# A change to a kernel

A Trainium2 kernel in Tile for eight cores. Each change is traced through the code before it is run; then its result is given, and at the end why.

## The inputs

From the reference program:

~~~python
kernel_name = 'mk_xattn_seq_d2_seqx_r2_ea539b'
~~~

The reference program's inputs, by name, type and shape, before any split over the cores:

~~~text
x: bfloat16 [4, 1024, 512]
ctx_768: bfloat16 [4, 1024, 384]
L0_xattn_Wq: bfloat16 [512, 1024]
L0_xattn_Wk: bfloat16 [384, 1024]
L0_xattn_Wv: bfloat16 [384, 1024]
L0_xattn_Wo: bfloat16 [1024, 512]
L0_xattn_bo: bfloat16 [512]
L0_xattn_gamma: bfloat16 [512]
L0_xattn_beta: bfloat16 [512]
L1_xattn_norm_w: bfloat16 [512]
L1_xattn_wq: bfloat16 [512, 512]
L1_xattn_wkv: bfloat16 [384, 1024]
L1_xattn_wout: bfloat16 [512, 512]
~~~

## The kernel

This version passes the check below.

~~~python
import ml_dtypes
import numpy as np
from collections import deque
from contextlib import ExitStack
from concourse import bass, mybir
from concourse.libnrt import PhysicalAddress, logical_to_physical_core_id
from concourse.kernels.custom_comms.operand import get_peer_info
F32 = mybir.dt.float32
BF = mybir.dt.bfloat16
ALU = mybir.AluOpType
ACTF = mybir.ActivationFunctionType
AX = mybir.AxisListType
ET = mybir.EngineType
P = 128
SHIFT = 30.0
GROUPS = [list(range(8))]
def input_shard_spec():
    return {
        "x": (("core_a", "core_b"), "hbm", None),
        "ctx_768": (("core_a", "core_b"), "hbm", None),
    }
def _rope_tables():
    inv_freq = 1.0 / 10000.0 ** (np.arange(0, 32, 2, dtype=np.float32) / 32)
    t = np.arange(1024, dtype=np.float32)
    fr = np.einsum("i,j->ij", t, inv_freq).astype(np.float32)
    c, s = np.cos(fr), np.sin(fr)
    return np.ascontiguousarray(np.concatenate([c, c, -s, s], axis=-1).astype(ml_dtypes.bfloat16))
def _phys(arm, rank):
    base = arm.logical - arm.logical % 8
    phys = logical_to_physical_core_id(base + rank, arm.node_id_4)
    return PhysicalAddress.from_phys(phys, node_id=arm.node_id_4)
def _peer(arm, sender, rank):
    return get_peer_info(sender, _phys(arm, rank))
def kernel(tc, ins, outs):
    nc = tc.nc
    out = outs[0]
    pid = nc.sync.partition_id()
    half = pid % 2
    x_d = ins["x"].rearrange("a t d -> (a t) d")
    ctx_d = ins["ctx_768"].rearrange("a t d -> (a t) d")
    rope = nc.inline_tensor(_rope_tables(), name="rope_tab")
    ident_d = nc.inline_tensor(np.eye(128).astype(ml_dtypes.bfloat16), name="ident_tab")
    with ExitStack() as es:
        sb = es.enter_context(tc.tile_pool(name="sb", bufs=1))
        wk2 = es.enter_context(tc.tile_pool(name="wk2", bufs=2))
        pP = es.enter_context(tc.tile_pool(name="pP", bufs=6))
        psS = es.enter_context(tc.psum_pool(name="psS", bufs=3))
        psA = es.enter_context(tc.psum_pool(name="psA", bufs=1))
        psM = es.enter_context(tc.psum_pool(name="psM", bufs=1))
        mhalf = sb.tile([P, 16], F32, name="mhalf")
        nc.gpsimd.memset(mhalf[:], -0.5)
        ident = sb.tile([P, P], BF, name="ident")
        gb = sb.tile([P, 8], F32, name="gb")
        gam, bet = gb[:, 0:4], gb[:, 4:8]
        nw = sb.tile([P, 4], F32, name="nw")
        bo = sb.tile([P, 512], BF, name="bo")
        x_sb = sb.tile([P, 4, 512], BF, name="x_sb")
        ctx_sb = sb.tile([P, 4, 384], BF, name="ctx_sb")
        wk_sb = sb.tile([P, 3, 1024], BF, name="wk_sb")
        wq_sb = sb.tile([P, 4, 1024], BF, name="wq_sb", tag="wq")
        wv_sb = sb.tile([P, 3, 1024], BF, name="wv_sb")
        wo_sb = sb.tile([P, 8, 512], BF, name="wo_sb")
        w1q_sb = sb.tile([P, 4, 512], BF, name="w1q_sb")
        w1kv_sb = sb.tile([P, 3, 1024], BF, name="w1kv_sb")
        w1o_sb = sb.tile([P, 4, 512], BF, name="w1o_sb")
        rtab = sb.tile([P, 4, 4, 16], BF, name="rtab")
        x_r = x_d[:, :].rearrange("(n p) d -> p n d", p=P)
        ctx_r = ctx_d[:, :].rearrange("(n p) d -> p n d", p=P)
        wk_r = ins["L0_xattn_Wk"].rearrange("(k p) n -> p k n", p=P)
        wq_r = ins["L0_xattn_Wq"].rearrange("(k p) n -> p k n", p=P)
        wv_r = ins["L0_xattn_Wv"].rearrange("(k p) n -> p k n", p=P)
        small = sb.tile([P, 12], BF, name="small")
        nc.sync.dma_start(x_sb[:, 0:2, :], x_r[:, 0:2, :])
        nc.scalar.dma_start(ident[:], ident_d[:, :])
        nc.scalar.dma_start(ctx_sb[:], ctx_r)
        with nc.allow_non_contiguous_dma(reason="small"):
            nc.sync.dma_start(small[:, 0:4], ins["L0_xattn_gamma"].rearrange("(k p) -> p k", p=P))
            nc.sync.dma_start(small[:, 4:8], ins["L0_xattn_beta"].rearrange("(k p) -> p k", p=P))
        nc.sync.dma_start(wk_sb[:, :, 0:256], wk_r[:, :, 0:256])
        nc.scalar.dma_start(wq_sb[:, :, 0:256], wq_r[:, :, 0:256])
        nc.sync.dma_start(wv_sb[:, :, 0:512], wv_r[:, :, 0:512])
        nc.sync.dma_start(wk_sb[:, :, 256:1024], wk_r[:, :, 256:1024])
        nc.sync.dma_start(wq_sb[:, :, 256:1024], wq_r[:, :, 256:1024])
        nc.sync.dma_start(x_sb[:, 2:4, :], x_r[:, 2:4, :])
        nc.sync.dma_start(wv_sb[:, :, 512:1024], wv_r[:, :, 512:1024])
        with nc.allow_non_contiguous_dma(reason="small"):
            nc.sync.dma_start(small[:, 8:12], ins["L1_xattn_norm_w"].rearrange("(k p) -> p k", p=P))
        nc.sync.dma_start(bo[:], ins["L0_xattn_bo"].rearrange("(o n) -> o n", o=1).broadcast_to([P, 512]))
        nc.sync.dma_start(rtab[:].rearrange("p n a b -> p n (a b)"),
                          rope[bass.ds(half * 512, 512), :].rearrange("(n p) c -> p n c", p=P))
        nc.sync.dma_start(w1kv_sb[:], ins["L1_xattn_wkv"].rearrange("(k p) n -> p k n", p=P))
        nc.sync.dma_start(wo_sb[:], ins["L0_xattn_Wo"].rearrange("(k p) n -> p k n", p=P))
        nc.sync.dma_start(w1q_sb[:], ins["L1_xattn_wq"].rearrange("(k p) n -> p k n", p=P))
        nc.sync.dma_start(w1o_sb[:], ins["L1_xattn_wout"].rearrange("(k p) n -> p k n", p=P))
        KN, VN = 4 * 512, 4 * 8 * 65
        ctxT = sb.tile([P, 3, 512], BF, name="ctxT")
        hT = sb.tile([P, 4, 512], BF, name="hT", tag="hT")
        KVo = [sb.tile([P, KN + VN], BF, name=f"KVo{g}") for g in range(2)]
        KVr = [sb.tile([P, KN + VN], BF, name=f"KVr{g}") for g in range(2)]
        QT = sb.tile([P, 8, 512], BF, name="QT")
        part = sb.tile([P, 8, 260], F32, name="part", tag="part")
        O = sb.tile([P, 4, 1024], BF, name="O", tag="O")
        OT = sb.tile([P, 8, 512], BF, name="OT", tag="OT")
        x1 = sb.tile([P, 4, 512], F32, name="x1")
        K1N, V1N = 4 * 512, 4 * 16 * 33
        KV1o = sb.tile([P, K1N + V1N], BF, name="KV1o")
        KV1r = sb.tile([P, K1N + V1N], BF, name="KV1r")
        Q1z = sb.tile([P, 4, 4, 2, 128], BF, name="Q1z")
        q1t = sb.tile([P, 4, 2, 512], BF, name="q1t")
        k1n = sb.tile([P, 4, 512], BF, name="k1n", tag="k1n")
        R0 = sb.tile([P, 16, 4], F32, name="R0")
        R1 = sb.tile([P, 4, 16], F32, name="R1")
        def kt_ap(t, g, p4):
            return t[g][:, p4 * 512:(p4 + 1) * 512]
        def v_ap(t, g):
            return t[g][:, KN:KN + VN].rearrange("p (k h d) -> p k h d", k=4, d=65)
        def v1_ap(t):
            return t[:, K1N:K1N + V1N].rearrange("p (k h d) -> p k h d", k=4, d=33)
        for g in range(2):
            nc.vector.memset(v_ap(KVo, g)[:, :, :, 64:65], 1.0)
        nc.vector.memset(v1_ap(KV1o)[:, :, :, 32:33], 1.0)
        def ring(name, shape, dt):
            return psS.tile(shape, dt, name=name, tag="S")
        def mbank(name, shape, dt):
            return psM.tile(shape, dt, name=name, tag="M")
        def ecopy(eng, dst, src):
            if eng == "a":
                nc.scalar.copy(dst, src)
            else:
                nc.vector.tensor_copy(dst, src)
        st = sb.tile([P, 4, 6], F32, name="st")
        mv = sb.tile([P, 4, 2], F32, name="mv")
        rstd = sb.tile([P, 4], F32, name="rstd")
        xh = sb.tile([P, 4, 512], BF, name="xh", tag="xh")
        def layernorm(b):
            for n in (2 * b, 2 * b + 1):
                nc.vector.bn_stats(st[:, n, :], x_sb[:, n, :])
                nc.vector.bn_aggr(mv[:, n, :], st[:, n, :])
            sl = slice(2 * b, 2 * b + 2)
            nc.vector.tensor_scalar(rstd[:, sl], mv[:, sl, 1], 1e-5, None, ALU.add)
            nc.gpsimd.tensor_tensor(rstd[:, sl], rstd[:, sl], mhalf[:, 0:2], ALU.pow)
            for n in (2 * b, 2 * b + 1):
                nc.vector.tensor_scalar(xh[:, n, :], x_sb[:, n, :], mv[:, n, 0:1], rstd[:, n:n + 1],
                                        ALU.subtract, ALU.mult)
        man = tc.manual_schedule(engines={ET.PE, ET.Activation, ET.DVE, ET.Pool})
        man.__enter__()
        layernorm(0)
        nc.gpsimd.tensor_copy(gb[:], small[:, 0:8])
        CYC = 0.52
        def t_ctx():
            pa = ring("tp", [P, 1024], BF)
            pb = ring("tp", [P, 512], BF)
            for k in range(3):
                for n in range(4):
                    t, c = (pa, k * 4 + n) if k < 2 else (pb, n)
                    nc.tensor.transpose(t[:, c * P:(c + 1) * P], ctx_sb[:, n, k * P:(k + 1) * P], ident[:])
            nc.scalar.copy(ctxT[:, 0:2, :].rearrange("p k c -> p (k c)"), pa[:])
            return lambda: nc.vector.tensor_copy(ctxT[:, 2, :], pb[:])
        def t_h(b, al=mbank):
            ps = al("tp", [P, 1024], BF)
            for k in range(4):
                for n in range(2):
                    nc.tensor.transpose(ps[:, (k * 2 + n) * P:(k * 2 + n + 1) * P],
                                        xh[:, 2 * b + n, k * P:(k + 1) * P], ident[:])
            for k in range(4):
                nc.vector.tensor_scalar(hT[:, k, b * 256:(b + 1) * 256], ps[:, k * 256:(k + 1) * 256],
                                        gam[:, k:k + 1], bet[:, k:k + 1], ALU.mult, ALU.add)
            yield CYC
        def q_proj(b, p0, np_, e, al=mbank):
            ps = al("qp", [P, np_, 256], F32)
            for i in range(np_):
                p = p0 + i
                for k in range(4):
                    nc.tensor.matmul(ps[:, i, :], lhsT=wq_sb[:, k, p * P:(p + 1) * P],
                                     rhs=hT[:, k, b * 256:(b + 1) * 256], start=(k == 0), stop=(k == 3))
                if i < np_ - 1:
                    yield CYC
            ecopy(e, QT[:, p0:p0 + np_, b * 256:(b + 1) * 256], ps[:])
            yield CYC
        def k_proj(p0, np_, e, al=mbank):
            ps = al("kp", [P, np_, 512], F32)
            for i in range(np_):
                p = p0 + i
                for k in range(3):
                    nc.tensor.matmul(ps[:, i, :], lhsT=wk_sb[:, k, p * P:(p + 1) * P],
                                     rhs=ctxT[:, k, :], start=(k == 0), stop=(k == 2))
                if i < np_ - 1:
                    yield 0.8
            o = (p0 % 4) * 512
            ecopy(e, KVo[p0 // 4][:, o:o + 512 * np_], ps[:].rearrange("p a c -> p (a c)"))
            yield 0.8
        def v_proj(kt0, g, e):
            ps = ring("vp", [P, 2, 512], F32)
            for i in range(2):
                kt = kt0 + i
                for k in range(3):
                    nc.tensor.matmul(ps[:, i, :], lhsT=ctxT[:, k, kt * P:(kt + 1) * P],
                                     rhs=wv_sb[:, k, g * 512:(g + 1) * 512], start=(k == 0), stop=(k == 2))
                if i == 0:
                    yield 0.8
            ecopy(e, v_ap(KVo, g)[:, kt0:kt0 + 2, :, 0:64], ps[:].rearrange("p a (h d) -> p a h d", d=64))
            yield 0.8
        def ot_tr(b, g):
            ps = mbank("otp", [P, 4, 256], BF)
            for i in range(4):
                p = 4 * g + i
                for n in range(2):
                    nc.tensor.transpose(ps[:, i, n * P:(n + 1) * P], O[:, 2 * b + n, p * P:(p + 1) * P], ident[:])
            nc.vector.tensor_copy(OT[:, 4 * g:4 * g + 4, b * 256:(b + 1) * 256], ps[:])
            yield CYC
        rst = sb.tile([P, 4, 6], F32, name="rst")
        rmv = sb.tile([P, 4, 2], F32, name="rmv")
        rr = sb.tile([P, 4], F32, name="rr")
        xn = sb.tile([P, 4, 512], BF, name="xn", tag="xh")
        xnT = sb.tile([P, 4, 512], BF, name="xnT")
        def wo_proj(q):
            ps = mbank("wo", [P, 512], F32)
            for p in range(8):
                nc.tensor.matmul(ps[:], lhsT=OT[:, p, q * P:(q + 1) * P], rhs=wo_sb[:, p, :],
                                 start=(p == 0), stop=(p == 7))
                if p % 2 and p < 7:
                    yield CYC
            nc.vector.scalar_tensor_tensor(x1[:, q, :], ps[:], 0.125, x1[:, q, :], ALU.mult, ALU.add)
            def post():
                nc.vector.bn_stats(rst[:, q, :], x1[:, q, :])
                nc.vector.bn_aggr(rmv[:, q, :], rst[:, q, :])
                yield
                nc.vector.scalar_tensor_tensor(rr[:, q:q + 1], rmv[:, q, 0:1], rmv[:, q, 0:1], rmv[:, q, 1:2],
                                               ALU.mult, ALU.add)
                nc.vector.tensor_scalar(rr[:, q:q + 1], rr[:, q:q + 1], 1e-5, None, ALU.add)
                nc.gpsimd.tensor_tensor(rr[:, q:q + 1], rr[:, q:q + 1], mhalf[:, 0:1], ALU.pow)
                yield
                nc.vector.tensor_scalar(xn[:, q, :], x1[:, q, :], rr[:, q:q + 1], None, ALU.mult)
            vq.append(post())
            yield CYC
        def xn_tr(q):
            flush()
            ps = mbank("tp", [P, 512], BF)
            for k in range(4):
                nc.tensor.transpose(ps[:, k * P:(k + 1) * P], xn[:, q, k * P:(k + 1) * P], ident[:])
            nc.vector.tensor_copy(xnT[:, :, q * P:(q + 1) * P], ps[:].rearrange("p (k c) -> p k c", k=4))
            yield CYC / 2
        vq = deque()
        def flush():
            while vq:
                for _ in vq.popleft():
                    pass
        def rope_norm(raw, tab, write, qscale):
            t1 = wk2.tile([P, 512], BF, name="t1", tag="t1")
            t2 = wk2.tile([P, 512], BF, name="t2", tag="t2")
            ss = wk2.tile([P, 16], F32, name="ss", tag="ss")
            rnb = wk2.tile([P, 16], BF, name="rnb", tag="rnb")
            r4 = raw[:].rearrange("p (h a d) -> p h a d", a=2, d=16)
            o4 = t2[:].rearrange("p (h a d) -> p h a d", a=2, d=16)
            cosb = tab[:, 0:2, :].rearrange("p a d -> p (a d)").unsqueeze(1).broadcast_to([P, 16, 32])
            nsb = tab[:, 2, :].unsqueeze(1).broadcast_to([P, 16, 16])
            psb = tab[:, 3, :].unsqueeze(1).broadcast_to([P, 16, 16])
            nc.vector.tensor_tensor(t1[:].rearrange("p (h d) -> p h d", d=32),
                                    raw[:].rearrange("p (h d) -> p h d", d=32), cosb, ALU.mult)
            nc.vector.tensor_tensor(o4[:, :, 0, :], r4[:, :, 1, :], nsb, ALU.mult)
            nc.vector.tensor_tensor(o4[:, :, 1, :], r4[:, :, 0, :], psb, ALU.mult)
            yield
            nc.vector.tensor_tensor(t1[:], t1[:], t2[:], ALU.add)
            nc.vector.tensor_tensor(t2[:], t1[:], t1[:], ALU.mult)
            yield
            nc.vector.tensor_reduce(ss[:], t2[:].rearrange("p (h d) -> p h d", d=32), AX.X, ALU.add)
            nc.vector.tensor_scalar(ss[:], ss[:], 1e-24, qscale, ALU.max, ALU.mult)
            nc.gpsimd.tensor_tensor(rnb[:], ss[:], mhalf[:], ALU.pow)
            yield
            yield
            yield
            write(t1, rnb)
        def k1_proj(kt, e):
            ps = mbank("k1p", [P, 512], F32)
            for k in range(3):
                nc.tensor.matmul(ps[:], lhsT=ctxT[:, k, kt * P:(kt + 1) * P], rhs=w1kv_sb[:, k, 0:512],
                                 start=(k == 0), stop=(k == 2))
            def wr(t1, rnb):
                nc.vector.tensor_tensor(k1n[:, kt, :].rearrange("p (h d) -> p h d", d=32),
                                        t1[:].rearrange("p (h d) -> p h d", d=32),
                                        rnb[:].unsqueeze(2).broadcast_to([P, 16, 32]), ALU.mult)
            kv = wk2.tile([P, 512], BF, name="raw", tag="raw")
            ecopy(e, kv[:], ps[:])
            vq.append(rope_norm(kv, rtab[:, kt], wr, 1.0))
            yield 0.8
        def v1_proj(kt, e):
            ps = mbank("v1p", [P, 512], F32)
            for k in range(3):
                nc.tensor.matmul(ps[:], lhsT=ctxT[:, k, kt * P:(kt + 1) * P], rhs=w1kv_sb[:, k, 512:1024],
                                 start=(k == 0), stop=(k == 2))
            ecopy(e, v1_ap(KV1o)[:, kt, :, 0:32], ps[:].rearrange("p (h d) -> p h d", d=32))
            yield 0.8
        def k1_tr(g):
            flush()
            ps = mbank("k1t", [P, 1024], BF)
            for i in range(2):
                t = 2 * g + i
                for j in range(4):
                    nc.tensor.transpose(ps[:, (i * 4 + j) * P:(i * 4 + j + 1) * P],
                                        k1n[:, j, t * P:(t + 1) * P], ident[:])
            nc.vector.tensor_copy(KV1o[:, g * 1024:(g + 1) * 1024], ps[:])
            yield CYC
        def q1_proj(q):
            ps = mbank("q1p", [P, 512], F32)
            for k in range(4):
                nc.tensor.matmul(ps[:], lhsT=xnT[:, k, q * P:(q + 1) * P], rhs=w1q_sb[:, k, :],
                                 start=(k == 0), stop=(k == 3))
                if k == 1:
                    yield CYC
            def wr(t1, rnb):
                for par in range(2):
                    nc.vector.tensor_tensor(
                        q1t[:, q, par, :].rearrange("p (h a d) -> p h a d", a=2, d=32)[:, :, par, :],
                        t1[:].rearrange("p (h a d) -> p h a d", a=2, d=32)[:, :, par, :],
                        rnb[:].rearrange("p (h a) -> p h a", a=2)[:, :, par].unsqueeze(2).broadcast_to([P, 8, 32]),
                        ALU.mult)
            raw = wk2.tile([P, 512], BF, name="raw", tag="raw")
            nc.vector.tensor_copy(raw[:], ps[:])
            vq.append(rope_norm(raw, rtab[:, q], wr, 1.0 / 32.0))
            yield CYC
        def q1_tr(q):
            flush()
            ps = mbank("q1tp", [P, 1024], BF)
            for i in range(8):
                t, par = i // 2, i % 2
                nc.tensor.transpose(ps[:, i * P:(i + 1) * P], q1t[:, q, par, t * P:(t + 1) * P], ident[:])
            nc.vector.tensor_copy(Q1z[:, q].rearrange("p t a c -> p (t a c)"), ps[:])
            yield CYC
        O1 = sb.tile([P, 4, 512], BF, name="O1", tag="k1n")
        O1T = sb.tile([P, 4, 512], BF, name="O1T")
        yb = sb.tile([P, 4, 512], BF, name="yb")
        evs = {}
        def o1_tr(q):
            ps = mbank("o1t", [P, 512], BF)
            for k in range(4):
                nc.tensor.transpose(ps[:, k * P:(k + 1) * P], O1[:, q, k * P:(k + 1) * P], ident[:])
            nc.vector.tensor_copy(O1T[:, :, q * P:(q + 1) * P], ps[:].rearrange("p (k c) -> p k c", k=4))
            yield CYC / 2
        def w1o_proj(q):
            ps = mbank("w1o", [P, 512], F32)
            for k in range(4):
                nc.tensor.matmul(ps[:], lhsT=O1T[:, k, q * P:(q + 1) * P], rhs=w1o_sb[:, k, :],
                                 start=(k == 0), stop=(k == 3))
                if k == 1:
                    yield CYC
            nc.vector.tensor_tensor(yb[:, q, :], ps[:], x1[:, q, :], ALU.add)
            yield CYC
        o5 = out.rearrange("b (h n p) d -> (b h) n p d", h=2, p=P)
        evs = {}
        def out_buf(q):
            evs[q] = sb.tile([P, 7, 512], BF, name=f"ev{q}", tag=("wq", "part", "OT", "O")[q])
            nc.vector.memset(evs[q][:], 0.0)
        def send_out(q):
            ev = evs[q]
            nc.sync.dma_start(o5[0, q, :, :], yb[:, q, :])
            with tc.collective(replica_groups=GROUPS, shared_outs=[ev[:]], sems=1, stream=f"out{q}") as cc:
                for arm in tc.SwitchCoreId([ET.Pool], n=128):
                    r = arm.logical % 8
                    if r:
                        pr = _peer(arm, arm.pa, 0)
                        cc.remote_dma(ev[:, r - 1, :], yb[:, q, :], remote_sem=cc.sems[0], pid=pr.peer_pid,
                                      routing_id=pr.peer_routing_id, dma_engine_mask=pr.peer_dma_mask)
                    else:
                        cc.wait_entry_barrier(synchronizes=[])
                        inc = sum(bin(_peer(arm, _phys(arm, k), 0).peer_dma_mask).count("1") for k in range(1, 8))
                        cc.wait_inc(cc.sems[0], inc, acquire=[ev[:]])
            nc.sync.dma_start(o5[1:8, q, :, :].rearrange("r p d -> p r d"), ev[:])
        def pair_send(pieces, name):
            with tc.collective(replica_groups=GROUPS, shared_outs=[d[:] for d, _ in pieces],
                               sems=len(pieces), stream=name) as cc:
                for arm in tc.SwitchCoreId([ET.Pool], n=128):
                    pr = _peer(arm, arm.pa, (arm.logical % 8) ^ 1)
                    for (d, s), sem in zip(pieces, cc.sems):
                        cc.remote_dma(d[:], s[:], remote_sem=sem, pid=pr.peer_pid, routing_id=pr.peer_routing_id,
                                      dma_engine_mask=pr.peer_dma_mask)
                        cc.wait_inc(sem, bin(pr.peer_dma_mask).count("1"), acquire=[d[:]])
        def send_kv(g):
            pair_send([(KVr[g], KVo[g])], f"kv{g}")
        def send_kv1():
            pair_send([(KV1r, KV1o)], "l1")
        chunks = []
        for p in range(8):
            for kp in range(2):
                chunks.append(("A", 0, p, kp))
        for p in range(8):
            for kp in range(2, 4):
                chunks.append(("B", 0, p, kp))
        for p in range(8):
            for kp in range(4):
                chunks.append(("C", 1, p, kp))
        for q in range(4):
            for tp in range(2):
                for kt in range(8):
                    chunks.append(("D", q, tp, kt))
        n = len(chunks)
        st_S, st_P, acc = {}, {}, {}
        def src0(kt):
            return (KVo, kt) if kt < 4 else (KVr, kt - 4)
        def S(i):
            kind, b, u, kk = chunks[i]
            s = psS.tile([P, 2, 512], F32, name="S", tag="S")
            if kind != "D":
                for j in range(2):
                    T, kt = src0(2 * kk + j)
                    for h in range(2):
                        r = slice(64 * h, 64 * h + 64)
                        nc.tensor.matmul(s[:, h, j * 256:(j + 1) * 256],
                                         lhsT=kt_ap(T, u // 4, u % 4)[r, kt * P:(kt + 1) * P],
                                         rhs=QT[r, u, b * 256:(b + 1) * 256], start=True, stop=True,
                                         skip_group_check=True)
            else:
                T, kt = (KV1o, kk) if kk < 4 else (KV1r, kk - 4)
                for h in range(2):
                    r = slice(64 * h, 64 * h + 64)
                    for tt in range(2):
                        c = (2 * u + tt) * 512 + kt * P
                        nc.tensor.matmul(s[:, h, tt * 256:(tt + 1) * 256], lhsT=T[r, c:c + P],
                                         rhs=Q1z[r, b, 2 * u + tt].rearrange("p a c -> p (a c)"),
                                         start=True, stop=True, skip_group_check=True)
            st_S[i] = s
        def E(i):
            kind = chunks[i][0]
            pt = pP.tile([P, 2, 512], BF, name="Pt", tag="Pt")
            nc.scalar.activation(pt[:], st_S.pop(i)[:], ACTF.Exp, bias=(0.0 if kind == "D" else -SHIFT))
            st_P[i] = pt
        def A(i):
            kind, b, u, kk = chunks[i]
            pt = st_P.pop(i)
            if kind != "D":
                first, last = kk == (2 if kind == "B" else 0), kk == (1 if kind == "A" else 3)
                if first:
                    acc[0] = psA.tile([P, 512], F32, name="acc", tag="acc")
                a = acc[0]
                for j in range(2):
                    T, kt = src0(2 * kk + j)
                    for h in range(2):
                        for q in range(2):
                            o = (h * 2 + q) * 65
                            nc.tensor.matmul(a[:, o:o + 65],
                                             lhsT=pt[:, h, j * 256 + q * P:j * 256 + (q + 1) * P],
                                             rhs=v_ap(T, u // 4)[:, kt, 2 * (u % 4) + h, :],
                                             start=(first and j == 0 and h == 0 and q == 0),
                                             stop=(last and j == 1), skip_group_check=True)
                if last:
                    if kind == "A":
                        nc.vector.tensor_copy(part[:, u, :], a[:, 0:260])
                        return
                    t = a
                    if kind == "B":
                        t = wk2.tile([P, 260], F32, name="tot", tag="tot")
                        nc.vector.tensor_tensor(t[:], a[:, 0:260], part[:, u, :], ALU.add)
                    tv = t[:, 0:260].rearrange("p (h q d) -> p h q d", h=2, d=65)
                    rc = R0[:, 2 * u:2 * u + 2, 2 * b:2 * b + 2]
                    nc.vector.reciprocal(rc, tv[:, :, :, 64])
                    nc.vector.tensor_tensor(
                        O[:, 2 * b:2 * b + 2, u * P:(u + 1) * P].rearrange("p q (h d) -> p h q d", h=2),
                        tv[:, :, :, 0:64], rc.unsqueeze(3).broadcast_to([P, 2, 2, 64]), ALU.mult)
            else:
                if kk == 0:
                    acc[0] = psA.tile([P, 512], F32, name="acc", tag="acc")
                a = acc[0]
                T, kt = (KV1o, kk) if kk < 4 else (KV1r, kk - 4)
                for i in range(8):
                    tt, h, par = i // 4, (i // 2) % 2, i % 2
                    c = tt * 256 + par * P
                    nc.tensor.matmul(a[:, i * 33:(i + 1) * 33], lhsT=pt[:, h, c:c + P],
                                     rhs=v1_ap(T)[:, kt, 8 * u + i, :],
                                     start=(kk == 0 and i == 0), stop=(kk == 7), skip_group_check=True)
                if kk == 7:
                    tv = a[:, 0:264].rearrange("p (h d) -> p h d", d=33)
                    rc = R1[:, b, 8 * u:8 * u + 8]
                    nc.vector.reciprocal(rc, tv[:, :, 32])
                    nc.vector.tensor_tensor(
                        O1[:, b, u * 256:(u + 1) * 256].rearrange("p (h d) -> p h d", d=32),
                        tv[:, :, 0:32], rc.unsqueeze(2).broadcast_to([P, 8, 32]), ALU.mult)
        def late_prep():
            nc.gpsimd.tensor_copy(nw[:], small[:, 8:12])
            nc.gpsimd.memset(q1t[:], 0.0)
            for n in range(4):
                nc.gpsimd.tensor_tensor(x1[:, n, :], x_sb[:, n, :], bo[:], ALU.add)
            for k in range(4):
                nc.gpsimd.tensor_scalar(w1q_sb[:, k, :], w1q_sb[:, k, :], nw[:, k:k + 1], 0.0, ALU.mult, ALU.add)
        def run(g):
            for _ in g:
                pass
        ctx_rest = t_ctx()
        run(t_h(0))
        ctx_rest()
        run(k_proj(0, 1, "a"))
        run(q_proj(0, 0, 1, "v", ring))
        run(v_proj(0, 0, "a"))
        S(0)
        E(0)
        S(1)
        E(1)
        run(k_proj(1, 1, "v"))
        run(q_proj(0, 1, 1, "v", ring))
        tasks = []
        def add(r, d, fn, *a):
            tasks.append((r, d, fn, a))
        add(0, 0, v_proj, 2, 0, "v")
        for p in range(2, 8):
            add(0, p - 2, k_proj, p, 1, "a")
            if p % 2 == 0:
                add(0, p - 2, q_proj, 0, p, 2, "v")
            if p == 2:
                add(1, 1, layernorm, 1)
            if p == 4:
                add(2, 4, v_proj, 0, 1, "a")
                add(2, 4, send_kv, 0)
                add(2, 4, v_proj, 2, 1, "v")
                add(3, 4, late_prep)
        add(6, 6, send_kv, 1)
        add(7, 9, t_h, 1)
        add(8, 13, k1_proj, 0, "v")
        add(8, 13, v1_proj, 0, "a")
        add(8, 13, q_proj, 1, 0, 2, "a")
        add(10, 14, k1_proj, 1, "v")
        add(10, 14, v1_proj, 1, "a")
        add(12, 15, k1_proj, 2, "v")
        add(12, 15, v1_proj, 2, "a")
        add(14, 17, k1_proj, 3, "v")
        add(14, 17, v1_proj, 3, "a")
        add(14, 17, q_proj, 1, 2, 2, "a")
        add(17, 19, ot_tr, 0, 0)
        add(17, 19, ot_tr, 0, 1)
        add(18, 20, wo_proj, 0)
        add(20, 21, q_proj, 1, 4, 2, "a")
        add(21, 22, k1_tr, 0)
        add(21, 22, k1_tr, 1)
        add(21, 22, send_kv1)
        add(22, 24, xn_tr, 0)
        add(22, 25, q_proj, 1, 6, 2, "a")
        add(23, 25, q1_proj, 0)
        add(24, 29, wo_proj, 1)
        add(28, 29, q1_tr, 0)
        add(30, 31, xn_tr, 1)
        add(31, 33, q1_proj, 1)
        add(33, 35, ot_tr, 1, 0)
        add(33, 35, ot_tr, 1, 1)
        add(35, 37, q1_tr, 1)
        add(36, 44, wo_proj, 2)
        add(38, 44, out_buf, 0)
        add(40, 44, xn_tr, 2)
        add(41, 44, o1_tr, 0)
        add(42, 44, q1_proj, 2)
        add(42, 44, w1o_proj, 0)
        add(42, 44, out_buf, 1)
        add(43, 44, send_out, 0)
        add(45, 46, q1_tr, 2)
        add(46, 51, wo_proj, 3)
        add(49, 51, xn_tr, 3)
        add(50, 52, o1_tr, 1)
        add(51, 52, q1_proj, 3)
        add(51, 53, w1o_proj, 1)
        add(51, 53, send_out, 1)
        add(54, 54, q1_tr, 3)
        add(55, 56, out_buf, 2)
        add(56, 57, out_buf, 3)
        add(58, 60, o1_tr, 2)
        add(58, 61, w1o_proj, 2)
        add(58, 62, send_out, 2)
        for i in range(len(tasks) - 2, -1, -1):
            r, d, fn, a = tasks[i]
            tasks[i] = (r, min(d, tasks[i + 1][1]), fn, a)
        todo = deque(tasks)
        cur = [None, 0]
        def bg(m, budget):
            while budget > 0 or (cur[0] and cur[1] <= m) or (not cur[0] and todo and todo[0][1] <= m):
                if cur[0] is None:
                    if not todo or (todo[0][0] > m and todo[0][1] > m):
                        break
                    _, d, fn, a = todo.popleft()
                    g = fn(*a)
                    if g is None:
                        continue
                    cur[:] = [g, d]
                c = next(cur[0], None)
                if c is None:
                    cur[0] = None
                else:
                    budget -= c
            for g in list(vq)[:2]:
                if next(g, 0) == 0:
                    vq.remove(g)
        nper = n // 2
        for m in range(nper):
            for j in (2 * m + 2, 2 * m + 3):
                if j < n:
                    S(j)
                    E(j)
            w = 1.05 if m < 31 else 0.53
            bg(m, w / 2)
            for j in (2 * m, 2 * m + 1):
                A(j)
            bg(m, w / 2)
        bg(nper, 99)
        assert not todo and cur[0] is None
        run(o1_tr(3))
        run(w1o_proj(3))
        send_out(3)
        man.__exit__(None, None, None)
~~~

## The check

Each version is built for the chip and then run in the instruction-level simulator with its race detector on. The run must end, and the outputs must be finite and agree with the reference within bounds. A version can fail by a data race, a semaphore race, a deadlock, NaN or inf, wrong values, a read of memory that it has not written, or a refusal by the build. The simulator fills memory that was never written with NaN and refuses most reads of bytes that still belong to an earlier tile. Tile gives a tile its slot at its first write; tiles of one tag take their slots in the order in which the code first writes them, while other ready work may be reordered; a deadlock over slots is found when the kernel is built.

## Change 1, to the kernel above

~~~diff
--- before.py
+++ after.py
@@ -144,9 +144,13 @@
                                         ALU.subtract, ALU.mult)
         man = tc.manual_schedule(engines={ET.PE, ET.Activation, ET.DVE, ET.Pool})
         man.__enter__()
+        warm = sb.tile([P, 512], BF, name="warm", tag="raw0")
+        nc.vector.memset(warm[:], 0.0)
+        wps = ring("warm", [P, 512], F32)
+        for _ in range(9):
+            nc.tensor.matmul(wps[:], lhsT=warm[:, 0:P], rhs=warm[:], start=True, stop=True)
         layernorm(0)
         nc.gpsimd.tensor_copy(gb[:], small[:, 0:8])
-        CYC = 0.52
         def t_ctx():
             pa = ring("tp", [P, 1024], BF)
             pb = ring("tp", [P, 512], BF)
@@ -155,17 +159,30 @@
                     t, c = (pa, k * 4 + n) if k < 2 else (pb, n)
                     nc.tensor.transpose(t[:, c * P:(c + 1) * P], ctx_sb[:, n, k * P:(k + 1) * P], ident[:])
             nc.scalar.copy(ctxT[:, 0:2, :].rearrange("p k c -> p (k c)"), pa[:])
-            return lambda: nc.vector.tensor_copy(ctxT[:, 2, :], pb[:])
-        def t_h(b, al=mbank):
-            ps = al("tp", [P, 1024], BF)
+            nc.scalar.copy(ctxT[:, 2, :], pb[:])
+        def h_evac(b, k, src, e):
+            o = hT[:, k, b * 256:(b + 1) * 256]
+            if e == "a":
+                nc.scalar.activation(o, src, ACTF.Identity, bias=bet[:, k:k + 1], scale=gam[:, k:k + 1])
+            else:
+                nc.vector.tensor_scalar(o, src, gam[:, k:k + 1], bet[:, k:k + 1], ALU.mult, ALU.add)
+        def t_h0():
+            ps = [ring("tp", [P, 512], BF) for _ in range(2)]
+            for n in range(2):
+                for k in range(4):
+                    nc.tensor.transpose(ps[k % 2][:, (k // 2) * 256 + n * P:(k // 2) * 256 + (n + 1) * P],
+                                        xh[:, n, k * P:(k + 1) * P], ident[:])
+            for k in range(4):
+                h_evac(0, k, ps[k % 2][:, (k // 2) * 256:(k // 2 + 1) * 256], "va"[k % 2])
+        def t_h1():
+            ps = mbank("tp", [P, 1024], BF)
             for k in range(4):
                 for n in range(2):
                     nc.tensor.transpose(ps[:, (k * 2 + n) * P:(k * 2 + n + 1) * P],
-                                        xh[:, 2 * b + n, k * P:(k + 1) * P], ident[:])
-            for k in range(4):
-                nc.vector.tensor_scalar(hT[:, k, b * 256:(b + 1) * 256], ps[:, k * 256:(k + 1) * 256],
-                                        gam[:, k:k + 1], bet[:, k:k + 1], ALU.mult, ALU.add)
-            yield CYC
+                                        xh[:, 2 + n, k * P:(k + 1) * P], ident[:])
+            for k in range(4):
+                h_evac(1, k, ps[:, k * 256:(k + 1) * 256], "v")
+            yield 0
         def q_proj(b, p0, np_, e, al=mbank):
             ps = al("qp", [P, np_, 256], F32)
             for i in range(np_):
@@ -174,9 +191,9 @@
                     nc.tensor.matmul(ps[:, i, :], lhsT=wq_sb[:, k, p * P:(p + 1) * P],
                                      rhs=hT[:, k, b * 256:(b + 1) * 256], start=(k == 0), stop=(k == 3))
                 if i < np_ - 1:
-                    yield CYC
+                    yield 1
             ecopy(e, QT[:, p0:p0 + np_, b * 256:(b + 1) * 256], ps[:])
-            yield CYC
+            yield 0
         def k_proj(p0, np_, e, al=mbank):
             ps = al("kp", [P, np_, 512], F32)
             for i in range(np_):
@@ -185,10 +202,10 @@
                     nc.tensor.matmul(ps[:, i, :], lhsT=wk_sb[:, k, p * P:(p + 1) * P],
                                      rhs=ctxT[:, k, :], start=(k == 0), stop=(k == 2))
                 if i < np_ - 1:
-                    yield 0.8
+                    yield 1
             o = (p0 % 4) * 512
             ecopy(e, KVo[p0 // 4][:, o:o + 512 * np_], ps[:].rearrange("p a c -> p (a c)"))
-            yield 0.8
+            yield 0
         def v_proj(kt0, g, e):
             ps = ring("vp", [P, 2, 512], F32)
             for i in range(2):
@@ -196,10 +213,8 @@
                 for k in range(3):
                     nc.tensor.matmul(ps[:, i, :], lhsT=ctxT[:, k, kt * P:(kt + 1) * P],
                                      rhs=wv_sb[:, k, g * 512:(g + 1) * 512], start=(k == 0), stop=(k == 2))
-                if i == 0:
-                    yield 0.8
             ecopy(e, v_ap(KVo, g)[:, kt0:kt0 + 2, :, 0:64], ps[:].rearrange("p a (h d) -> p a h d", d=64))
-            yield 0.8
+            yield 0
         def ot_tr(b, g):
             ps = mbank("otp", [P, 4, 256], BF)
             for i in range(4):
@@ -207,7 +222,7 @@
                 for n in range(2):
                     nc.tensor.transpose(ps[:, i, n * P:(n + 1) * P], O[:, 2 * b + n, p * P:(p + 1) * P], ident[:])
             nc.vector.tensor_copy(OT[:, 4 * g:4 * g + 4, b * 256:(b + 1) * 256], ps[:])
-            yield CYC
+            yield 0
         rst = sb.tile([P, 4, 6], F32, name="rst")
         rmv = sb.tile([P, 4, 2], F32, name="rmv")
         rr = sb.tile([P, 4], F32, name="rr")
@@ -219,7 +234,7 @@
                 nc.tensor.matmul(ps[:], lhsT=OT[:, p, q * P:(q + 1) * P], rhs=wo_sb[:, p, :],
                                  start=(p == 0), stop=(p == 7))
                 if p % 2 and p < 7:
-                    yield CYC
+                    yield 1
             nc.vector.scalar_tensor_tensor(x1[:, q, :], ps[:], 0.125, x1[:, q, :], ALU.mult, ALU.add)
             def post():
                 nc.vector.bn_stats(rst[:, q, :], x1[:, q, :])
@@ -232,19 +247,14 @@
                 yield
                 nc.vector.tensor_scalar(xn[:, q, :], x1[:, q, :], rr[:, q:q + 1], None, ALU.mult)
             vq.append(post())
-            yield CYC
+            yield 0
         def xn_tr(q):
-            flush()
             ps = mbank("tp", [P, 512], BF)
             for k in range(4):
                 nc.tensor.transpose(ps[:, k * P:(k + 1) * P], xn[:, q, k * P:(k + 1) * P], ident[:])
             nc.vector.tensor_copy(xnT[:, :, q * P:(q + 1) * P], ps[:].rearrange("p (k c) -> p k c", k=4))
-            yield CYC / 2
+            yield 0
         vq = deque()
-        def flush():
-            while vq:
-                for _ in vq.popleft():
-                    pass
         def rope_norm(raw, tab, write, qscale):
             t1 = wk2.tile([P, 512], BF, name="t1", tag="t1")
             t2 = wk2.tile([P, 512], BF, name="t2", tag="t2")
@@ -282,31 +292,27 @@
             kv = wk2.tile([P, 512], BF, name="raw", tag="raw")
             ecopy(e, kv[:], ps[:])
             vq.append(rope_norm(kv, rtab[:, kt], wr, 1.0))
-            yield 0.8
+            yield 0
         def v1_proj(kt, e):
             ps = mbank("v1p", [P, 512], F32)
             for k in range(3):
                 nc.tensor.matmul(ps[:], lhsT=ctxT[:, k, kt * P:(kt + 1) * P], rhs=w1kv_sb[:, k, 512:1024],
                                  start=(k == 0), stop=(k == 2))
             ecopy(e, v1_ap(KV1o)[:, kt, :, 0:32], ps[:].rearrange("p (h d) -> p h d", d=32))
-            yield 0.8
-        def k1_tr(g):
-            flush()
-            ps = mbank("k1t", [P, 1024], BF)
-            for i in range(2):
-                t = 2 * g + i
-                for j in range(4):
-                    nc.tensor.transpose(ps[:, (i * 4 + j) * P:(i * 4 + j + 1) * P],
-                                        k1n[:, j, t * P:(t + 1) * P], ident[:])
-            nc.vector.tensor_copy(KV1o[:, g * 1024:(g + 1) * 1024], ps[:])
-            yield CYC
+            yield 0
+        def k1_tr(kt):
+            ps = mbank("k1t", [P, 4, P], BF)
+            for t in range(4):
+                nc.tensor.transpose(ps[:, t, :], k1n[:, kt, t * P:(t + 1) * P], ident[:])
+            nc.vector.tensor_copy(KV1o[:, 0:K1N].rearrange("p (t c) -> p t c", t=4)[:, :, kt * P:(kt + 1) * P], ps[:])
+            yield 0
         def q1_proj(q):
             ps = mbank("q1p", [P, 512], F32)
             for k in range(4):
                 nc.tensor.matmul(ps[:], lhsT=xnT[:, k, q * P:(q + 1) * P], rhs=w1q_sb[:, k, :],
                                  start=(k == 0), stop=(k == 3))
                 if k == 1:
-                    yield CYC
+                    yield 1
             def wr(t1, rnb):
                 for par in range(2):
                     nc.vector.tensor_tensor(
@@ -317,15 +323,14 @@
             raw = wk2.tile([P, 512], BF, name="raw", tag="raw")
             nc.vector.tensor_copy(raw[:], ps[:])
             vq.append(rope_norm(raw, rtab[:, q], wr, 1.0 / 32.0))
-            yield CYC
+            yield 0
         def q1_tr(q):
-            flush()
             ps = mbank("q1tp", [P, 1024], BF)
             for i in range(8):
                 t, par = i // 2, i % 2
                 nc.tensor.transpose(ps[:, i * P:(i + 1) * P], q1t[:, q, par, t * P:(t + 1) * P], ident[:])
             nc.vector.tensor_copy(Q1z[:, q].rearrange("p t a c -> p (t a c)"), ps[:])
-            yield CYC
+            yield 0
         O1 = sb.tile([P, 4, 512], BF, name="O1", tag="k1n")
         O1T = sb.tile([P, 4, 512], BF, name="O1T")
         yb = sb.tile([P, 4, 512], BF, name="yb")
@@ -335,16 +340,16 @@
             for k in range(4):
                 nc.tensor.transpose(ps[:, k * P:(k + 1) * P], O1[:, q, k * P:(k + 1) * P], ident[:])
             nc.vector.tensor_copy(O1T[:, :, q * P:(q + 1) * P], ps[:].rearrange("p (k c) -> p k c", k=4))
-            yield CYC / 2
+            yield 0
         def w1o_proj(q):
             ps = mbank("w1o", [P, 512], F32)
             for k in range(4):
                 nc.tensor.matmul(ps[:], lhsT=O1T[:, k, q * P:(q + 1) * P], rhs=w1o_sb[:, k, :],
                                  start=(k == 0), stop=(k == 3))
                 if k == 1:
-                    yield CYC
+                    yield 1
             nc.vector.tensor_tensor(yb[:, q, :], ps[:], x1[:, q, :], ALU.add)
-            yield CYC
+            yield 0
         o5 = out.rearrange("b (h n p) d -> (b h) n p d", h=2, p=P)
         evs = {}
         def out_buf(q):
@@ -473,129 +478,120 @@
                     nc.vector.tensor_tensor(
                         O1[:, b, u * 256:(u + 1) * 256].rearrange("p (h d) -> p h d", d=32),
                         tv[:, :, 0:32], rc.unsqueeze(2).broadcast_to([P, 8, 32]), ALU.mult)
-        def late_prep():
+        def run(g):
+            if g is not None:
+                for _ in g:
+                    pass
+        def x1_init(q):
+            nc.gpsimd.tensor_tensor(x1[:, q, :], x_sb[:, q, :], bo[:], ALU.add)
+        def w1q_scale(k):
+            nc.gpsimd.tensor_scalar(w1q_sb[:, k, :], w1q_sb[:, k, :], nw[:, k:k + 1], 0.0, ALU.mult, ALU.add)
+        def q1t_zero():
             nc.gpsimd.tensor_copy(nw[:], small[:, 8:12])
             nc.gpsimd.memset(q1t[:], 0.0)
-            for n in range(4):
-                nc.gpsimd.tensor_tensor(x1[:, n, :], x_sb[:, n, :], bo[:], ALU.add)
-            for k in range(4):
-                nc.gpsimd.tensor_scalar(w1q_sb[:, k, :], w1q_sb[:, k, :], nw[:, k:k + 1], 0.0, ALU.mult, ALU.add)
-        def run(g):
-            for _ in g:
-                pass
-        ctx_rest = t_ctx()
-        run(t_h(0))
-        ctx_rest()
+        slots = {}
+        def at(slot, fn, *a, step=1):
+            slots.setdefault(slot, []).append((fn, a, step))
+        at(0, v_proj, 2, 0, "v")
+        at(0, k_proj, 2, 1, "a")
+        at(1, q_proj, 0, 2, 2, "v", step=0)
+        at(1, layernorm, 1)
+        at(2, k_proj, 3, 1, "a")
+        at(3, v_proj, 0, 1, "v")
+        at(3, q1t_zero)
+        at(4, k_proj, 4, 1, "a")
+        at(5, q_proj, 0, 4, 2, "v", step=0)
+        at(5, send_kv, 0)
+        at(6, k_proj, 5, 1, "a")
+        at(7, v_proj, 2, 1, "v")
+        at(8, k_proj, 6, 1, "a")
+        at(9, q_proj, 0, 6, 2, "v", step=0)
+        at(10, k_proj, 7, 1, "a")
+        at(11, t_h1)
+        at(12, k1_proj, 0, "v")
+        at(12, send_kv, 1)
+        at(13, v1_proj, 0, "a")
+        at(14, q_proj, 1, 0, 2, "a")
+        for i in range(1, 4):
+            at(8 + 8 * i, k1_proj, i, "v") if i > 1 else at(17, k1_proj, i, "v")
+            at(9 + 8 * i, v1_proj, i, "a") if i > 1 else at(18, v1_proj, i, "a")
+            at(12 + 8 * i if i > 1 else 20, q_proj, 1, 2 * i, 2, "a")
+            at(8 + 2 * i, x1_init, i)
+        at(9, x1_init, 0)
+        for k in range(4):
+            at(20 + 2 * k, w1q_scale, k)
+            at((22, 26, 34, 42)[k], k1_tr, k)
+        at(43, send_kv1)
+        at(27, ot_tr, 0, 0)
+        at(33, ot_tr, 0, 1)
+        at(38, wo_proj, 0)
+        at(44, wo_proj, 1)
+        at(48, xn_tr, 0)
+        at(49, q1_proj, 0)
+        at(51, xn_tr, 1)
+        at(52, q1_proj, 1)
+        at(57, ot_tr, 1, 0)
+        at(59, q1_tr, 0)
+        at(62, q1_tr, 1)
+        at(65, ot_tr, 1, 1)
+        at(66, wo_proj, 2, step=2)
+        at(74, wo_proj, 3, step=2)
+        at(81, xn_tr, 2)
+        at(82, q1_proj, 2, step=2)
+        at(83, out_buf, 0)
+        at(85, o1_tr, 0)
+        at(86, w1o_proj, 0, step=2)
+        at(89, send_out, 0)
+        at(89, xn_tr, 3)
+        at(92, q1_tr, 2)
+        at(93, q1_proj, 3, step=2)
+        at(94, out_buf, 1)
+        at(98, o1_tr, 1)
+        at(100, w1o_proj, 1, step=2)
+        at(103, send_out, 1)
+        at(104, q1_tr, 3)
+        at(106, out_buf, 2)
+        at(108, out_buf, 3)
+        at(114, o1_tr, 2)
+        at(116, w1o_proj, 2, step=2)
+        at(119, send_out, 2)
+        run_q = deque()
+        def bg(slot):
+            run_q.extend([fn, a, step, slot] for fn, a, step in slots.pop(slot, ()))
+            while run_q and run_q[0][3] <= slot:
+                it = run_q[0]
+                if it[0] is not None:
+                    it[1], it[0] = it[0](*it[1]), None
+                while it[1] is not None and next(it[1], 0):
+                    if it[2]:
+                        it[3] = slot + it[2]
+                        break
+                else:
+                    run_q.popleft()
+            if vq and next(vq[0], 0) == 0:
+                vq.popleft()
+        t_ctx()
+        t_h0()
         run(k_proj(0, 1, "a"))
         run(q_proj(0, 0, 1, "v", ring))
-        run(v_proj(0, 0, "a"))
         S(0)
         E(0)
         S(1)
         E(1)
-        run(k_proj(1, 1, "v"))
+        run(k_proj(1, 1, "a"))
         run(q_proj(0, 1, 1, "v", ring))
-        tasks = []
-        def add(r, d, fn, *a):
-            tasks.append((r, d, fn, a))
-        add(0, 0, v_proj, 2, 0, "v")
-        for p in range(2, 8):
-            add(0, p - 2, k_proj, p, 1, "a")
-            if p % 2 == 0:
-                add(0, p - 2, q_proj, 0, p, 2, "v")
-            if p == 2:
-                add(1, 1, layernorm, 1)
-            if p == 4:
-                add(2, 4, v_proj, 0, 1, "a")
-                add(2, 4, send_kv, 0)
-                add(2, 4, v_proj, 2, 1, "v")
-                add(3, 4, late_prep)
-        add(6, 6, send_kv, 1)
-        add(7, 9, t_h, 1)
-        add(8, 13, k1_proj, 0, "v")
-        add(8, 13, v1_proj, 0, "a")
-        add(8, 13, q_proj, 1, 0, 2, "a")
-        add(10, 14, k1_proj, 1, "v")
-        add(10, 14, v1_proj, 1, "a")
-        add(12, 15, k1_proj, 2, "v")
-        add(12, 15, v1_proj, 2, "a")
-        add(14, 17, k1_proj, 3, "v")
-        add(14, 17, v1_proj, 3, "a")
-        add(14, 17, q_proj, 1, 2, 2, "a")
-        add(17, 19, ot_tr, 0, 0)
-        add(17, 19, ot_tr, 0, 1)
-        add(18, 20, wo_proj, 0)
-        add(20, 21, q_proj, 1, 4, 2, "a")
-        add(21, 22, k1_tr, 0)
-        add(21, 22, k1_tr, 1)
-        add(21, 22, send_kv1)
-        add(22, 24, xn_tr, 0)
-        add(22, 25, q_proj, 1, 6, 2, "a")
-        add(23, 25, q1_proj, 0)
-        add(24, 29, wo_proj, 1)
-        add(28, 29, q1_tr, 0)
-        add(30, 31, xn_tr, 1)
-        add(31, 33, q1_proj, 1)
-        add(33, 35, ot_tr, 1, 0)
-        add(33, 35, ot_tr, 1, 1)
-        add(35, 37, q1_tr, 1)
-        add(36, 44, wo_proj, 2)
-        add(38, 44, out_buf, 0)
-        add(40, 44, xn_tr, 2)
-        add(41, 44, o1_tr, 0)
-        add(42, 44, q1_proj, 2)
-        add(42, 44, w1o_proj, 0)
-        add(42, 44, out_buf, 1)
-        add(43, 44, send_out, 0)
-        add(45, 46, q1_tr, 2)
-        add(46, 51, wo_proj, 3)
-        add(49, 51, xn_tr, 3)
-        add(50, 52, o1_tr, 1)
-        add(51, 52, q1_proj, 3)
-        add(51, 53, w1o_proj, 1)
-        add(51, 53, send_out, 1)
-        add(54, 54, q1_tr, 3)
-        add(55, 56, out_buf, 2)
-        add(56, 57, out_buf, 3)
-        add(58, 60, o1_tr, 2)
-        add(58, 61, w1o_proj, 2)
-        add(58, 62, send_out, 2)
-        for i in range(len(tasks) - 2, -1, -1):
-            r, d, fn, a = tasks[i]
-            tasks[i] = (r, min(d, tasks[i + 1][1]), fn, a)
-        todo = deque(tasks)
-        cur = [None, 0]
-        def bg(m, budget):
-            while budget > 0 or (cur[0] and cur[1] <= m) or (not cur[0] and todo and todo[0][1] <= m):
-                if cur[0] is None:
-                    if not todo or (todo[0][0] > m and todo[0][1] > m):
-                        break
-                    _, d, fn, a = todo.popleft()
-                    g = fn(*a)
-                    if g is None:
-                        continue
-                    cur[:] = [g, d]
-                c = next(cur[0], None)
-                if c is None:
-                    cur[0] = None
-                else:
-                    budget -= c
-            for g in list(vq)[:2]:
-                if next(g, 0) == 0:
-                    vq.remove(g)
+        run(v_proj(0, 0, "v"))
         nper = n // 2
         for m in range(nper):
             for j in (2 * m + 2, 2 * m + 3):
                 if j < n:
                     S(j)
                     E(j)
-            w = 1.05 if m < 31 else 0.53
-            bg(m, w / 2)
+            bg(2 * m)
             for j in (2 * m, 2 * m + 1):
                 A(j)
-            bg(m, w / 2)
-        bg(nper, 99)
-        assert not todo and cur[0] is None
+            bg(2 * m + 1)
+        assert not slots and not run_q and not vq
         run(o1_tr(3))
         run(w1o_proj(3))
         send_out(3)
~~~

### Trace

1. Hunks in order.
 - Warm-up: a new `warm` tile ([P,512] BF, pool `sb`, tag "raw0"), a ring tile `wps`, nine matmuls; `CYC` deleted.
 - `t_ctx`: `pb` is now evacuated by ScalarE at once.
 - `t_h` is split into `h_evac`, `t_h0` (two ring tiles) and `t_h1` (mbank).
 - Yields become 1 or 0; `v_proj` has no mid yield.
 - `flush` is removed from `xn_tr`, `k1_tr`, `q1_tr`; `k1_tr` now handles one kt.
 - `late_prep` is split into `x1_init`, `w1q_scale`, `q1t_zero`.
 - Task list and budget are replaced by fixed slots and `run_q`; the start order changes.

2. Names. Every `yield CYC` in `q_proj`, `ot_tr`, `wo_proj`, `xn_tr`, `k1_tr`, `q1_proj`, `q1_tr`, `o1_tr` and `w1o_proj` is replaced. `ctx_rest`, `flush` and `late_prep` have no callers left. `ring` is defined above the warm-up. No dangling name.

3. SBUF space, since `warm` adds 1024 bytes per partition. Small items plus `bo`: 1408. Inputs and weights through `small`: 52128. `ctxT`, `hT`: 59296. `KVo`, `KVr` (4 × 8256): 92320. `QT`, `part`, `O`, `OT`, `x1`: 133408. `KV1o`, `KV1r` (8320 each): 150048. `Q1z`, `q1t`, `k1n`: 170528. Statistics, `R0`, `R1`, `xh`: 175456. `xnT`, `O1T`, `yb`: 187744. `wk2`: 8448, giving 196192. `pP`: 12288, giving 208480. `warm`: 209504. The Trainium skill's SBUF page leaves about 208 KiB, so about 3,300 bytes remain.

4. PSUM. Tag "S" has 3 slots of two banks, plus one bank each for `psA` and `psM`: 8. `wps` is one bank inside an S slot. The warm matmuls read a memset tile and nobody reads `wps`, so it is released after its last matmul.

5. Can the ring deadlock at the start? First writes run `wps`, `pa`, `pb`, ps0, ps1, q_proj 0, S(0), S(1), q_proj 1, v_proj. ps0 needs `wps` released, which is earlier on PE. ps1 needs the copy of `pa`, first on ScalarE. q_proj 0 needs the copy of `pb`, second on ScalarE and ahead of any `h_evac`. Each later tile likewise waits only on instructions earlier in program order, so no cycle forms.

6. `t_h0` layout: k lands in `ps[k % 2]`, columns `(k // 2) * 256 + n * P`; the evacuation reads `(k // 2) * 256` for 256 columns. k=3 uses ps1, 256 to 511, on both sides. ps0 is read only by VectorE and ps1 only by ScalarE, so the two readers use different tiles. ScalarE's `Identity` with scale `gam` and bias `bet` gives the same affine; both are [P,1] fp32 from `gb`, and the Trainium skill's ScalarE page allows pointer scale and bias and PSUM input.

7. The scheduler `bg`. On a yield of 1 with step 1 the entry gets `slot + 1` and stays at the head, blocking later work; with step 0 the loop continues; a yield of 0 ends the loop and pops it. Every instruction precedes the 0. Non-generators give None and pop. The blocking head also means no second mbank tile is opened while `wo_proj` or `q_proj` holds the single M bank.

8. First chunks. S(2p) is emitted at m = p−1, before `bg(2p-2)`. For p=2 that is before slot 2: `k_proj` 2 at slot 0 and `q_proj(0,2,2)` whole at slot 1. p=4, before slot 6: slots 4 and 5. p=6, before slot 10: slots 8 and 9. p=7, before slot 12: slot 10. A(1) needs kt 2 and 3: `v_proj(2,0)` runs in `bg(0)`. A(8), after `bg(8)`, needs group 1: slots 3 and 7. `send_kv` 0 at 5 follows k 3 (slot 2); `send_kv` 1 at 12 follows k 7 (slot 10).

9. With `flush` gone, does `k1_tr` read `k1n` before its write? `rope_norm` takes six `next` calls, one per slot, only on `vq[0]`. k1_proj 0 at slot 12: done 17. 1 at 17: starts 18, done 23. 2 at 24: done 29. 3 at 32: done 37. `k1_tr` sits at 22, 26, 34, 42. `v1_proj` runs at 13, 18, 25, 33. `send_kv1` at 43 follows all of these.

10. `k1_tr` target: the view `(t c)` with t=4 puts t at `t*512 + kt*P`, equal to `c = (2*u+tt)*512 + kt*P` in S. Same layout as before.

11. Middle trips. O for u=3 is complete before slot 23 and for u=7 before 31; `ot_tr` is at 27 and 33. `wo_proj` 0 runs 38 to 41, its post takes 41 to 43; `wo_proj` 1 ends at 47, post 47 to 49. `xn_tr` 0 at 48, 1 at 51. `q1_proj` 0 ends at 50, rope 50 to 55; `q1_proj` 1 ends at 53, rope 56 to 61. `q1_tr` at 59 and 62: the tightest gap is 61 against 62, and still in order. S(64) is before slot 62 and uses Q1z 0; S(80) is before 78. `x1_init` at 9, 10, 12, 14, `q1t_zero` at 3 and `w1q_scale` by 26 precede their readers.

12. Late trips. C for u=7 ends before slot 63; `ot_tr(1,1)` at 65. `wo_proj` 2 ends at 72, post to 74; `wo_proj` 3 ends at 80, post to 82. `xn_tr` 2 at 81, 3 at 89. `q1_proj` 2 ends at 84, rope 84 to 89, `q1_tr` at 92, S(96) before 94. `q1_proj` 3 ends at 95, rope to 100, `q1_tr` at 104, S(112) before 110. O1 for q=0, 1, 2 ends before slots 79, 95, 111; `o1_tr` at 85, 98, 114. `w1o_proj` ends at 88, 102, 118; sends at 89, 103, 119. Last slot visited is 127, so the closing assert holds.

13. Shared tags. `xn` (43) follows the last `xh` read (11). O1 (first write after slot 70) follows `k1n`'s last read (42). ev0 (84) follows `wq` (37); ev1 (95) follows `part` (about 31); ev2 (106) follows `OT` (80); ev3 (108) follows `O` (65). None is reclaimed early.

14. Pool order: `send_kv` 0, `send_kv` 1, `send_kv1`, then outputs, identical on all cores; in `pair_send` each core's `cc.remote_dma` precedes its own `cc.wait_inc`. Semaphores and collective bodies are unchanged.

15. Forecast: no fault is found on the printed lines. The riskiest new access is `q1_tr` 1 at slot 62 reading `q1t`, closed by the rope write that `bg` emits through `next(vq[0], 0)` at slot 61. The version should pass.

Verdict before the run: it passes the check (chance of passing: 88 in 100).

### Result

The version passed the check.

## Why change 1 passed

A near version deadlocked:

~~~text
concourse.bass_interp.DeadlockException: Deadlock detected!
Tile qp_1696 (needed by I-1697, InstMatmult from kernel.py::192) is waiting for a slot of tag 'M' of pool 'psM' (bufs=1); all of that tag's slots are held by wo_1677.
If the tiles on a line above must be live at the same time, raise bufs= for their tag or give some of them another tag.
Core 0, ins I-1698, InstMatmult from kernel.py::192 deadlocked waiting for instruction I-1697, InstMatmult from kernel.py::192 to start in instruction I-1698
Core 0, ins I-1699, InstMatmult from kernel.py::192 deadlocked waiting for instruction I-1698, InstMatmult from kernel.py::192 to start in instruction I-1699
[cut]
~~~

From that version to this one (the hunks that bear on the fault; 16 others are left out):

~~~diff
--- before.py
+++ after.py
@@ -193,7 +192,7 @@
                                      rhs=hT[:, k, b * 256:(b + 1) * 256], start=(k == 0), stop=(k == 3))
                 if i < np_ - 1:
-                    yield CYC
+                    yield 1
             ecopy(e, QT[:, p0:p0 + np_, b * 256:(b + 1) * 256], ps[:])
-            yield CYC
+            yield 0
         def k_proj(p0, np_, e, al=mbank):
             ps = al("kp", [P, np_, 512], F32)
@@ -236,5 +235,5 @@
                                  start=(p == 0), stop=(p == 7))
                 if p % 2 and p < 7:
-                    yield CYC
+                    yield 1
             nc.vector.scalar_tensor_tensor(x1[:, q, :], ps[:], 0.125, x1[:, q, :], ALU.mult, ALU.add)
             def post():
@@ -526,5 +525,5 @@
         at(27, ot_tr, 0, 0)
         at(33, ot_tr, 0, 1)
-        at(35, wo_proj, 0)
+        at(38, wo_proj, 0)
         at(44, wo_proj, 1)
         at(48, xn_tr, 0)
@@ -557,19 +556,17 @@
         at(116, w1o_proj, 2, step=2)
         at(119, send_out, 2)
-        run_q = []
+        run_q = deque()
         def bg(slot):
-            for fn, a, step in slots.pop(slot, ()):
-                g = fn(*a)
-                if g is not None:
-                    run_q.append([g, slot, step])
-            for it in list(run_q):
-                if it[1] > slot:
-                    continue
-                while next(it[0], None) is not None:
+            run_q.extend([fn, a, step, slot] for fn, a, step in slots.pop(slot, ()))
+            while run_q and run_q[0][3] <= slot:
+                it = run_q[0]
+                if it[0] is not None:
+                    it[1], it[0] = it[0](*it[1]), None
+                while it[1] is not None and next(it[1], 0):
                     if it[2]:
-                        it[1] = slot + it[2]
+                        it[3] = slot + it[2]
                         break
                 else:
-                    run_q.remove(it)
+                    run_q.popleft()
             if vq and next(vq[0], 0) == 0:
                 vq.popleft()
~~~

The easiest place to break is the single bank of `psM`: `wo_proj`, `q_proj`, `k_proj` and the transposes share tag "M", and `wo_proj` spreads its eight matmuls over several slots. The near version's `bg` advanced every entry of `run_q` independently. `at(35, wo_proj, 0)` was still open when the loop's `q_proj` for `i=3`, at slot 36, opened its own M tile. Under the manual schedule that matmul stood on PE ahead of the remaining `wo` matmuls, and the slot is freed only after those and the evacuation. The message says exactly this: `qp_1696` waits for tag 'M', held by `wo_1677`.

Of the edits between them, two bear on this pair. `at(38, wo_proj, 0)` starts after that `q_proj` ends at 37 and finishes at 41, before `k1_tr` 3 at 42. In the new `bg`, `while run_q and run_q[0][3] <= slot` advances only the head, and `run_q.popleft()` comes only after a generator's last instruction, so no later task opens an M tile in between. The move alone would clear this pair, and the new `bg` alone would delay the `q_proj`; neither alone was run. The deciding rule, slots held until the tile's last use with one buffer, comes from the message and `bufs=1`.

On a chip. No chip run of this version is shown, and a pass in the simulator leaves that open.

The trace in hindsight. The forecast was right. Step 7 decided it: the blocking head means no second M tile opens while `wo_proj` or `q_proj` holds the bank, the hazard the near version met. Its final step named `q1_tr` 1 as riskiest instead; recounted, rope 56 to 61 against 62 holds. Step 11 has a false number: "`x1_init` at 9, 10, 12, 14". At slot 14 `q_proj` heads the queue and yields 1, so `x1_init` 3 is emitted in slot 15, still long before `wo_proj` 3. The byte total of step 3 (209504, about 3,300 left) and the slot counts of steps 8, 9 and 12 recount correctly. The pass settles, for the check, that the tiles fit and that the start order of the ring does not deadlock; it does not show the exact byte total.

To carry over. When hand-scheduled generators share a one-buffer PSUM tag, check whether another task can open that tag between a generator's yields, with its remaining matmuls later in the same engine's order. Check the rule that advances tasks as well as the slot numbers.
